# Row spreading for the bucketed windows moved from TensorE broadcasts to a DRAM round trip with SBUF row buffers, with the schedule shifted to suit

A Trainium2 kernel in raw Bass, reviewed for correctness before it was run.

## The reference

~~~python
import numpy as np
import jax
import jax.numpy as jnp
def _softmax(x, axis=-1):
    return jax.nn.softmax(x, axis=axis)
def _gelu(x):
    return jax.nn.gelu(x, approximate=True)
def _silu(x):
    return jax.nn.silu(x)
def _sigmoid(x):
    return jax.nn.sigmoid(x)
def _layernorm(x, axis=-1, eps=1e-05):
    m = jnp.mean(x, axis=axis, keepdims=True)
    v = jnp.var(x, axis=axis, keepdims=True)
    return (x - m) / jnp.sqrt(v + eps)
def _scatter_add(tgt, idx, src, axis=0):
    return tgt.at[idx].add(src)
def _segment_sum(src, seg, n):
    return jax.ops.segment_sum(src, seg, n)
kernel_name = 'mk_gnn_resnorm_d1_gnn_r16_bf87d7'
def setup_inputs(seed: int=0):
    np.random.seed(seed)
    _w = jnp.asarray
    def _rec_inputs():
        import jax
        import jax.numpy as jnp
        _gk = jax.random.key(seed)
        x = 0.0002542 + 0.9999 * jax.random.normal(jax.random.fold_in(_gk, 1), (6250, 128), jnp.float32)
        src = jax.random.randint(jax.random.fold_in(_gk, 2), (100000,), 0, 6250, jnp.int32)
        dst = jnp.minimum((6250 * jax.random.uniform(jax.random.fold_in(_gk, 3), (100000,)) ** 2.0).astype(jnp.int32), 99999)
        _o = jnp.argsort(dst, stable=True)
        src = src[_o]
        dst = dst[_o]
        edge_type_4 = jax.random.randint(jax.random.fold_in(_gk, 12), (100000,), 0, 4, jnp.int32)
        return (x, src, dst, edge_type_4)
    x, src, dst, edge_type_4 = _rec_inputs()
    def _L0_gnn_setup():
        import jax, jax.numpy as jnp
        import numpy as np
        N_NODES = 6250
        N_EDGES = 40000
        D = 128
        N_REL = 4
        N_LAYERS = 3
        def _rgcn_conv(x, edge_index, edge_type, W, root, bias):
            src, dst = (edge_index[0], edge_index[1])
            x_src = x[src]
            out = x @ root + bias
            for r in range(N_REL):
                mask = (edge_type == r).astype(x.dtype)
                s = jax.ops.segment_sum(x_src * mask[:, None], dst, num_segments=N_NODES)
                c = jax.ops.segment_sum(mask, dst, num_segments=N_NODES)
                mean = s / jnp.maximum(c, 1.0)[:, None]
                out = out + mean @ W[r]
            return out
        key = jax.random.key(seed)
        k = jax.random.split(key, 6)
        edge_index = jax.random.randint(k[0], (2, N_EDGES), 0, N_NODES, dtype=jnp.int32)
        edge_type = jax.random.randint(k[1], (N_EDGES,), 0, N_REL, dtype=jnp.int32)
        x_init = jax.random.normal(k[2], (N_NODES, D), dtype=jnp.float32)
        scale = 1.0 / np.sqrt(D)
        weights = jax.random.normal(k[3], (N_LAYERS, N_REL, D, D), dtype=jnp.float32) * scale
        roots = jax.random.normal(k[4], (N_LAYERS, D, D), dtype=jnp.float32) * scale
        biases = jax.random.normal(k[5], (N_LAYERS, D), dtype=jnp.float32) * 0.01
        return {'edge_index': edge_index, 'edge_type': edge_type, 'x_init': x_init, 'weights': weights, 'roots': roots, 'biases': biases}
    _L0_gnn_all = _L0_gnn_setup()
    _L0_gnn_in = {k: v for k, v in _L0_gnn_all.items() if k in ('weights', 'roots', 'biases')}
    del _L0_gnn_all
    return {'x': x, 'src': src, 'dst': dst, 'edge_type_4': edge_type_4, 'L0_gnn_weights': _L0_gnn_in['weights'], 'L0_gnn_roots': _L0_gnn_in['roots'], 'L0_gnn_biases': _L0_gnn_in['biases']}
def reference(x, src, dst, edge_type_4, L0_gnn_weights, L0_gnn_roots, L0_gnn_biases):
    import jax
    import jax.numpy as jnp
    def _L0_gnn_ref(edge_index, edge_type, x_init, weights, roots, biases):
        import jax, jax.numpy as jnp
        import numpy as np
        N_NODES = 6250
        N_EDGES = 40000
        D = 128
        N_REL = 4
        N_LAYERS = 3
        def _rgcn_conv(x, edge_index, edge_type, W, root, bias):
            src, dst = (edge_index[0], edge_index[1])
            x_src = x[src]
            out = x @ root + bias
            for r in range(N_REL):
                mask = (edge_type == r).astype(x.dtype)
                s = jax.ops.segment_sum(x_src * mask[:, None], dst, num_segments=N_NODES)
                c = jax.ops.segment_sum(mask, dst, num_segments=N_NODES)
                mean = s / jnp.maximum(c, 1.0)[:, None]
                out = out + mean @ W[r]
            return out
        x = x_init
        for l in range(N_LAYERS - 1):
            x = _rgcn_conv(x, edge_index, edge_type, weights[l], roots[l], biases[l])
            x = jax.nn.relu(x)
        x = _rgcn_conv(x, edge_index, edge_type, weights[-1], roots[-1], biases[-1])
        return x
    edge_index = jnp.stack([src, dst])
    x = _layernorm(x + _L0_gnn_ref(edge_index, edge_type_4, x, L0_gnn_weights, L0_gnn_roots, L0_gnn_biases), axis=-1)
    return x
_drawn_inputs = setup_inputs
def setup_inputs(seed=0):
    import zlib
    import numpy as np
    out = dict(_drawn_inputs(seed))
    spreads = {}
    factors = {'L0_gnn_biases': 7.639}
    for name, (base, spread) in spreads.items():
        noise = np.random.default_rng([zlib.crc32(name.encode()), seed]).standard_normal(out[name].shape)
        drawn = base * np.exp(spread * noise) if base else spread * noise
        out[name] = jnp.asarray(drawn.astype(out[name].dtype))
    for name, factor in factors.items():
        out[name] = (out[name] * factor).astype(out[name].dtype)
    return out
~~~

## The kernel before

This version passed the check below.

Parts that the change does not touch are left out, as marked.

~~~python
import itertools
import math
import numpy as np
import concourse.bass as bass
import concourse.mybir as mybir
from contextlib import ExitStack
F32 = mybir.dt.float32
I32 = mybir.dt.int32
U8 = mybir.dt.uint8
BF16 = mybir.dt.bfloat16
F16 = mybir.dt.float16
F32R = mybir.dt.float32r
ALU = mybir.AluOpType
ACT = mybir.ActivationFunctionType
AX = mybir.AxisListType
P = 128
D = 128
NR = 4
NL = 3
RW = 1024
FAR = 1000000
EPS = 1e-5
WINDOWS = (5, 13, 15)
DENSE, FOUR, BUCKET = 5, 4, 256
SPAN = 116
START_PE, START_POOL = 185.0, 90.0
STRAIGHT = 3
BANK = 4
REACH = 50, 68, 86, 128
STRIDES = 107, 122, 128
LAG, ENDING, BEHIND, SPREAD, TURN, EASE, ROWS = 12.0, 100.0, 20.0, 10.0, 6.0, 4.0, 1.5
CH, PIECE, TAHEAD, LATER = 4, 2, 4, 2
GATHER = 1.36, 1.25
LAST = 10
# ... lines 35 to 118 left out
def constants(N, E):
    pl = Plan(N, E)
    e = np.arange(P, dtype=np.float32)
    return {
        "c_ident": np.eye(P, dtype=np.float32),
        "c_iota": np.tile(e, (P, 1)),
# ... lines 125 to 128 left out
        "c_odd": np.tile(np.concatenate([odd_rows(c, np.float32) for c in pl.reaches]), (P, 1)),
        "c_odd16": np.tile(np.concatenate([odd_rows(NR * c, np.float16) for c in pl.strides]), (P, 1)),
        "c_irep": np.tile(np.repeat(np.arange(max([P] + [c * pl.NB for _, _, c in pl.win]), dtype=np.float16), 4), (P, 1)),
    }
def schedule(pl, R, first, spare):
    land = 2.5
    NPC = len(pl.pieces)
    NX = -(-pl.NB // 4)
    layers = []
    def cost(li, it):
# ... lines 139 to 143 left out
        if it[0] == "C":
            c, m = pl.win[it[1]][2], len(pl.pieces[it[2]])
            if it[1] in pl.built[li]:
                return m * (0.44 + 0.22 * c), 0.44 * m * c, 1.0 * m
            return m * 0.44, 0.0, 0.4 * m
        if it[0] == "T":
            return 0.3, 0.0, 0.0
        if it[0] in "BD":
            m, half = len(pl.duos[it[2]]), pl.shared[li]
            return (0.23 if it[0] == "B" else 0.46) * m, (0.45 if half else 0.36) * m, (0.3 if half else 0.44) * m
        return {"N": (0.0, 2.0, 0.0), "M": (0.0, 0.0, 0.0), "F": (0.0, 0.7, 0.0), "G": (0.9, 0.6, 0.0)}[it[0]]
    for li in range(NL):
        W, KH, sparse = pl.W[li], pl.KH[li], pl.sparse[li]
        NS = len(sparse)
# ... lines 158 to 174 left out
        for w in range(min(W, pl.D)):
            nxt = bins(w + 1) if w + 1 in pl.binned[li] else []
            many = len(nxt)
            for k in range(NPC):
                if li and w == 0 and k % 2 == 0:
                    dense.append(("X", li, k // 2))
                dense.append(("C", w, k))
                if k == 6 and w:
                    dense.append(("G", w - 1))
                while nxt and (many - len(nxt)) * (NPC - 6) < many * (k + 1):
                    dense.append(nxt.pop(0))
                if k == NPC - 4:
                    dense.append(("M", w))
                    if w + 1 in pl.binned[li]:
                        dense.append(("N", w + 1))
                if k == NPC - 2 and w + 1 == pl.D and w + 1 < W:
                    dense.append(("T", w + 1, 0))
            dense.append(("F", w))
        ND = len(pl.duos)
        for w in range(pl.D, W):
            nxt = bins(w + 1) if w + 1 in pl.binned[li] else []
            many = len(nxt)
            for k in range(ND):
# ... lines 198 to 200 left out
                    dense.append(("T", w + 1, 0))
                dense.append(("B", w, k))
                if k:
                    dense.append(("D", w, k - 1))
                if k == 3:
                    dense.append(("G", w - 1))
                while nxt and (many - len(nxt)) * (ND - 4) < many * (k + 1):
                    dense.append(nxt.pop(0))
                if k == ND - 3:
                    dense.append(("M", w))
                    if w + 1 in pl.binned[li]:
                        dense.append(("N", w + 1))
            dense += [("D", w, ND - 1), ("F", w)]
        dense.append(("G", W - 1))
        pace = max(1.0, (pool + sum(ntile) * gather - start - ENDING) / sum(max(cost(li, it)) for it in dense))
        due = start
        done, late = KH, list(range(KH))
        after = [min([c for c in range(1, W) if pl.need[pl.win[c][0]] > k], default=W) for k in late]
# ... lines 219 to 353 left out
def rgcn_kernel(nc, x, src, dst, typ, weights, roots, biases, c_ident, c_iota, c_tri, c_col, c_need,
                c_most, c_odd, c_odd16, c_irep, out):
    N, E = x.shape[0], src.shape[0]
    pl = Plan(N, E)
    NP, NG, NT, NB, NSL, TH = pl.NP, pl.NG, pl.NT, pl.NB, pl.NSL, pl.TH
    NT4 = NP * 8
    NW = NB * P + P
    NK = NR * N
    R = 9
    NS = 6
    SHEAD = 3
    YS = 4
    NO = 6
    NQ = 2
    AS = 3
    AF = 6
    TB = 3
    NZ = 4
    NPB = 2
    FULL = E // RW
    REST = E - FULL * RW
    EVEN = FULL // 16 * 16
    W = len(pl.win)
    NCH, NPC = len(pl.chunks), len(pl.pieces)
    NX = -(-NB // 4)
# ... lines 379 to 382 left out
    NN = len(sgroups)
# ... lines 384 to 386 left out
    KD = NR * pl.stride[0]
    assert set(pl.stride[:pl.D]) == {pl.stride[0]}
    DN, NKB, NQD, ND = pl.D, pl.NK, len(pl.quads), len(pl.duos)
    CUT = 4 * pl.win[DN - 1][1]
    SPARE = NB * P // 512
    FIRST = R + SPARE
    layers = schedule(pl, R, FIRST, SPARE)
    XT = list(range(4 * pl.win[pl.straight[0]][0], 4 * pl.win[pl.straight[-1]][1]))
    NXT = len(XT)
    xends = [4 * (pl.win[w][1] - pl.win[pl.straight[0]][0]) for w in pl.straight]
    xwin = [sum(j >= n for n in xends) for j in range(NXT)]
    NOX = 4
    XS = (0, 1, 5)
# ... lines 400 to 402 left out
    ta = tv = ny = 0
    for b in range(NX):
        ta += 1
        t_uses.append(("s_tA", ta))
    t_of, lasts = {}, []
    quad_no, duo_no, made = {}, {}, {}
    nd = na = 0
    by_dve = lambda li, it: pl.shared[li] and it[2] % 2 == 0
    for li, items in enumerate(layers):
        for n, it in enumerate(items):
            acc_at[li, n] = acc_total
            if it[0] == "A":
                for j, s in enumerate(it[1]):
# ... lines 416 to 420 left out
            elif it[0] == "C" and it[1] in pl.built[li]:
                for i in pl.pieces[it[2]]:
                    t_of[li, it, i] = len(t_uses)
                    ta += 1
                    t_uses.append(("s_tA", ta))
            elif it[0] == "T":
                t_of[li, it] = len(t_uses)
                quad_no[li, it[1], it[2]] = len(quad_no)
                nd, na = (nd + 1, na) if by_dve(li, it) else (nd, na + 1)
                made[li, it[1], it[2]] = ("s_ot", nd) if by_dve(li, it) else ("s_oa", na)
                t_uses.append(("s_ot", nd) if by_dve(li, it) else ("s_oz", na))
            elif it[0] == "B":
                t_of[li, it] = len(t_uses)
                duo_no[li, it[1], it[2]] = len(duo_no)
                t_uses.append(("s_gv", len(duo_no)))
            elif it[0] in "EY":
                t_of[li, ("E", it[1])] = len(t_uses)
# ... lines 438 to 482 left out
    with ctx:
        sb = lambda name, shape, dt=F32: ctx.enter_context(nc.sbuf_tensor(name, shape, dt))
        ps = lambda name, shape: ctx.enter_context(nc.psum_tensor(name, shape, F32))
        sem = lambda name: ctx.enter_context(nc.semaphore(name))
        ctx.enter_context(nc.allow_non_contiguous_dma("the biases and the rows' edges, one element a partition"))
        Y = [nc.dram_tensor(f"ytab{i}", [NK, D], F32).ap() for i in range(2)]
        h_dram = [x] + [nc.dram_tensor(f"hrows{li}", [N, D], F32).ap() for li in range(1, NL)]
        acc_dram = nc.dram_tensor("acc_dram", [(NB + 1) * P, D], F32).ap()
        NC = -(-(NK + P) // P)
        cnt_dram = nc.dram_tensor("cnt_dram", [NC * P, 1], F32).ap()
        w_dram = [nc.dram_tensor(f"w_dram{w}", [NR, pl.stride[w]], F32).ap() for w in range(W)]
        small_counts = [w > 0 and pl.win[w][2] <= 2 for w in range(DN)]
        a_dram = [nc.dram_tensor(f"a_dram{w}", [P, NB * KD], U8 if small_counts[w] else F16).ap() for w in range(DN)]
        kept = [g for g in range(NG) if g >= min(pl.G1[1:])]
        s_dram = {g: nc.dram_tensor(f"s_dram{g}", [P, 4 * (pl.reach[g] + 1)], F32).ap() for g in kept}
        stores, loads = {}, {}
        for n, (li, g) in enumerate(sgroups):
            if li == 0 and g in s_dram:
                stores[n] = 16 * (1 + sum(m % NS == n % NS for m in stores))
# ... lines 502 to 533 left out
        B = sb("node", [P, NW])
# ... lines 535 to 540 left out
        S = sb("S", [P, slot_at[NS]])
# ... lines 542 to 550 left out
        def weights_of(w):
            a = quarter(w)
            return cinvr[a:a + NR, w // 3, :] if w < DN else wt[a:a + NR, 0, (w - DN) // 3, :]
        cnt = sb("cnt", [NR, P])
        xidx = sb("xidx", [P, NXT], I32)
        nkey, nwc = sb("nkey", [P, NXT]), sb("nwc", [P, NXT])
        recr, reck = sb("recr", [P, NSL], F16), sb("reck", [P, NSL])
        WB = pl.WB
        OH = max(NO * (KD + 2) // 2 + NQ * 2 * P, 2 * 2 * 4 * P)
        PBW = 8 * P + 12 * max(width)
        vsize = max(NR * P + OH + NPB * PBW // 2, 4 * WB + 4 * TH + 4 * (NP + 2) + TH // 2)
        with nc.sbuf_tensor("V", [P, vsize], F32) as V:
            pass
# ... lines 564 to 592 left out
        RX = RW + 2
        early = 10 * RX + (scn + 1) // 2
        room = early + P + 2 * (NP + 2)
        KX = [NR * pl.stride[w] for w in pl.straight]
        tail_at, OX = room + NB * P, max(KX) + 2
        with nc.sbuf_tensor("rows", [P, tail_at + NOX * OX], F32) as U:
# ... lines 599 to 615 left out
        rep_of = lambda i: brep[:, 0:pl.span[i] * pl.parts[pl.phases[i][0]]].rearrange("p (b t) -> p b t", t=pl.span[i])
        xs = sb("xs", [P, 2, NB, D], F32R)
        with nc.sbuf_tensor("afull", [P, AF, PIECE, KD], F32R) as afull:
            pass
        gs = sb("gs", [P, 2, 2 * 2 * D], F32R)
        okb = sb("okb", [P, 6, NR * P + 2], F32R)
        over = 2 * 4 * D + 6 * (NR * P + 2)
        if over < AF * PIECE * KD:
            sb("afull_rest", [P, AF * PIECE * KD - over])
        over = max(over, AF * PIECE * KD)
        aring = sb("aring", [P, AS, CH, KD], F16)
        def counts(w, s):
            if small_counts[w]:
# ... lines 629 to 650 left out
            if j < in_w:
                return V[:, vfree + (j - in_s) * P:vfree + (j - in_s + 1) * P]
            if j < in_t:
                l, r = divmod(j - in_w, NR + 1)
                return wt[:, 1 + l, r, :] if r < NR else rt[:, 1 + l, :]
            return ring[:, ring_of[j] * P:(ring_of[j] + 1) * P]
        tbank = lambda u: (psT + psY)[u % TB]
        banks_of = lambda li, w: psC[pl.second[li][w]]
        names = ("s_e0 s_e1 s_e2 s_k0 s_k1 s_c s_x0 s_x1 s_x2 s_b s_w0 s_w1 s_fill s_idx s_dst s_tot s_prod s_end s_car s_aw s_vio "
                 "s_tp s_tev s_fl s_small s_sm s_st s_xt s_pb s_pc s_pv s_pu "
                 "s_ym s_rm s_yev s_rev s_tA s_tV s_S s_pe s_acc s_fin s_sq s_sd s_no s_v2 s_v3 "
                 "s_mask s_copy s_rep s_bd s_oh s_dn s_fd s_fp s_wd s_mb s_xa s_cv tSP tPE tACT tDVE tPOOL gd gp s_xw s_n1 "
                 "s_bt s_ot s_oa s_oz s_bg s_gv s_ok s_bdn s_xi s_xk s_xz s_xo s_xpe s_xe s_xg").split()
        q = {n: sem(n) for n in names}
        s_ring = [sem(f"s_ring{i}") for i in range(R)]
        s_spare = [sem(f"s_spare{i}") for i in range(SPARE)]
        s_xr = [sem(f"s_xr{i}") for i in range(NXT // 4)]
        s_yd = [sem(f"s_yd{i}") for i in range(YS)]
        s_hd = [sem(f"s_hd{i}") for i in range(YS)]
        s_as = [sem(f"s_as{i}") for i in range(AS)]
        s_so = [sem(f"s_so{i}") for i in range(NS)]
        s_si = [sem(f"s_si{i}") for i in range(NS)]
        s_z = [sem(f"s_z{i}") for i in range(NZ)]
        s_xs = [sem(f"s_xs{i}") for i in range(YS)]
        block = ctx.enter_context(nc.Block())
        base_ap = brow[:].rearrange("a h p -> a (h p)")
        base_col = lambda g: (g % 2) * NP + g // 2
        dview = dst.rearrange("(a e) -> a e", a=1)
        nxt0, nxt1 = min(8, NB - 3), min(20, NB - 2)
        row_parts = lambda m: [(a, b) for a, b in ((0, m // 16 * 16), (m // 16 * 16, m)) if b > a]
# ... lines 681 to 689 left out
        def sum_cols(e, li, it):
            bank, j, count = bank_of[li, it]
            if j == 0 and count:
                e.wait_ge(q["s_acc"], count)
            c = pl.reach[pl.sparse[li][it[1]]] if it[0] == "S" else pl.stride[it[1]]
            return part[bank][:, j * P:j * P + c]
        def t_free(e, u):
            if u >= TB:
                s, count = t_uses[u - TB]
                e.wait_ge(q[s], count)
        def store_y(e, li, k):
            n = y_no[li, k]
# ... lines 702 to 711 left out
        def y_stored(e, li):
            for s in range(YS):
                e.wait_ge(s_yd[s], sum(store_inc(n) for n in range(s, (li + 1) * NB, YS)))
        def h_stored(e, li):
            for s in range(YS):
                e.wait_ge(s_hd[s], sum(store_inc(n) for n in range(s, (li + 1) * NB, YS) if n >= NB))
        def a_view(w, k):
            ks = pl.chunks[k]
            return a_dram[w][:, ks[0] * KD:(ks[-1] + 1) * KD].rearrange("p (i c) -> p i c", c=KD)
        def load_rows(e, t, ap, s):
            e.dma_start(t[0:EVEN, :], ap[0:EVEN * RW].rearrange("(p j) -> p j", j=RW)).then_inc(s, 16)
        def load_tail(e, t, ap, s):
            if FULL > EVEN:
                e.dma_start(t[EVEN:FULL, :], ap[EVEN * RW:FULL * RW].rearrange("(p j) -> p j", j=RW)).then_inc(s, 16)
            if REST:
                e.dma_start(t[FULL:FULL + 1, 0:REST], ap[FULL * RW:E].rearrange("(a j) -> a j", a=1)).then_inc(s, 16)
        N_ROW = 16 * (1 + (FULL > EVEN) + (REST > 0))
        rowcol = dst[0:FULL * RW].rearrange("(p j) -> p j", j=RW)
        def sync_engine(e):
# ... lines 731 to 758 left out
            for k in range(NB):
                store_y(e, 0, k)
            e.wait_ge(q["s_xpe"], in_t)
            e.dma_start(wt[:, 1:3].rearrange("i l r o -> i (l r) o"), weights[1:3].rearrange("l r i o -> i (l r) o")).then_inc(q["s_w1"], 16)
            e.dma_start(rt[:, 1:3], roots[1:3].rearrange("l i o -> i l o")).then_inc(q["s_w1"], 16)
# ... lines 764 to 788 left out
        def sp_fast(e):
            last_piece = {cc: piece_no[li, ("C", w, min(2 * k + 1, NPC - 1))] for (li, w, k), cc in chunk_no.items()}
            def load_chunk(li, w, k):
                cc = chunk_no[li, w, k]
                if cc >= AS:
                    e.wait_ge(q["s_cv"], last_piece[cc - AS] + 1)
                    e.wait_ge(s_as[cc % AS], 16 * (cc // AS))
                e.dma_start(counts(w, cc % AS)[:, 0:len(pl.chunks[k]), :], a_view(w, k)).then_inc(s_as[cc % AS], 16)
# ... lines 797 to 806 left out
                first = g - pl.sparse[0][0]
                e.wait_ge(s_so[first % NS], stores[first])
                if n - NS in stores:
                    e.wait_ge(s_so[n % NS], stores[n - NS])
                e.wait_ge(q["s_pe"], n - NS + 1)
                e.dma_start(slot(n), s_dram[g]).then_inc(s_si[n % NS], 16)
            y_stored(e, 0)
            for n in range(min(YS, NX)):
                x_load(n)
            for li, items in enumerate(layers):
                order = [(w, k) for w in range(min(pl.W[li], DN)) if w not in pl.built[li] for k in range(NCH)]
                if li:
                    before = chunk_no[li, 0, 0]
# ... lines 820 to 856 left out
                for it in items:
# ... lines 858 to 876 left out
                            for b in range(min(NZ - 1, len(lasts))):
                                z_load(b)
                    elif it[0] == "N":
                        w = it[1]
                        e.wait_ge(q["s_n1"], w + 1)
                        e.dma_start(w_dram[w], weights_of(w)[:, 0:pl.stride[w]]).then_inc(q["s_wd"], 16)
                    elif it[0] == "M":
                        w = it[1]
                        f = f_no[li, ("F", w)]
                        e.wait_ge(q["s_wd"], 16 * (w + 1))
                        if f:
                            e.wait_ge(q["s_fp"], f)
                        e.dma_start(ms[:, 0:NR * pl.stride[w]], w_dram[w].rearrange("r c -> (r c)").partition_broadcast(P)).then_inc(q["s_mb"], 16)
                    elif it[0] == "C":
# ... lines 891 to 893 left out
                        if w in pl.built[li] and piece_no[li, it] == last_piece[cc]:
                            e.wait_ge(q["s_cv"], last_piece[cc] + 1)
                            e.dma_start(a_view(w, k), counts(w, cc % AS)[:, 0:len(pl.chunks[k]), :]).then_inc(s_as[cc % AS], 16)
                        while li and order and last_piece[chunk_no[li, 0, 0] + loaded - AS] <= piece_no[li, it] + TAHEAD:
# ... lines 898 to 926 left out
        AHEAD = min(FIRST, sbase[1])
# ... lines 928 to 935 left out
        def gather(e, n):
# ... lines 937 to 939 left out
            elif spare_of(n) is None and taken_by[place_of(n)]:
                e.wait_ge(q["s_xpe"], taken_by[place_of(n)])
            for i, t in enumerate(tiles[g]):
                m = rows_of[t]
# ... lines 944 to 946 left out
        def gpsimd_engine(e):
# ... lines 948 to 954 left out
            e.wait_ge(q["s_fill"], 1)
            e.wait_ge(q["s_xi"], 1)
            for j in range(NXT):
                if ring_of.get(j, headed) < headed:
# ... lines 959 to 1037 left out
        def tensor_engine(e):
# ... lines 1039 to 1055 left out
            NPH = len(pl.phases)
# ... lines 1057 to 1112 left out
        def pe_straight(e, a, b):
            for j in range(a, b):
# ... lines 1115 to 1118 left out
                if first and v > 1:
                    e.wait_ge(q["s_xe"], v - 1)
                if j % 4 == 0:
                    e.wait_ge(s_xr[j // 4], 64)
                e.wait_ge(q["s_xo"], j + 1)
                e.matmul(xbank[v][:, 0:KX[v]], x_row(j), okx[j % NOX][:, 0:KX[v]], start=first, stop=(j == xends[v] - 1)
                         ).then_inc(q["s_xpe"], 1)
        def pe_turned(e, v):
            e.wait_ge(q["s_xe"], v + 1)
            for r in range(NR):
                c = pl.stride[pl.straight[v]]
                last = e.matmul(psRB[:, v * P:v * P + c], wt[:, 0, r, :], xe[v][:, r * c:(r + 1) * c], start=(r == 0), stop=(r == NR - 1))
            last.then_inc(q["s_xg"], 1)
        def pe_fast(e):
            e.wait_ge(q["s_tev"], 4)
# ... lines 1134 to 1136 left out
            for li, items in enumerate(layers):
                for pos, it in enumerate(items):
# ... lines 1139 to 1157 left out
                    elif it[0] == "Y":
                        pe_block(e, li + 1, it[1])
                    elif it[0] == "H":
                        pe_rows(e, li + 1, it[1])
                    elif it[0] == "C":
                        pe_chunk(e, li, it)
                    elif it[0] == "T":
                        pe_spread(e, li, it)
                    elif it[0] == "B":
                        pe_pick(e, li, it)
                    elif it[0] == "D":
                        pe_sums(e, li, it)
                    elif it[0] == "G":
                        f = f_no[li, ("F", it[1])]
# ... lines 1172 to 1184 left out
                        last.then_inc(q["s_fin"], 1)
        def pe_bins(e, w, g):
            a, b, _ = pl.win[w]
            n, v = width[w], g % NPB
            if g == a and w:
                e.wait_ge(q["s_n1"], w)
                li = [li for li in range(NL) if w in pl.binned[li]][0]
                taken = [v for v in range(pl.W[li]) if pl.second[li][v]]
                if taken:
                    e.wait_ge(q["s_fd"], f_no[li, ("F", taken[-1])] + 1)
            e.wait_ge(q["s_pb"], g + 1)
            e.wait_ge(q["s_pv"], g + 1)
            for i in range(4):
# ... lines 1198 to 1204 left out
        def pe_chunk(e, li, it):
# ... lines 1206 to 1217 left out
            def dense(slot, i, t_at, ends):
                m = bw[i]
                a = afull[0:m, slot, i % PIECE, :]
                if built:
                    e.wait_ge(q["s_tA"], t_uses[t_at][1])
                for s in range(2):
                    last = e.matmul(bank[:, 0:KD], xs[0:m, s, i, :], a, start=(i == 0 and s == 0), stop=(i == NB - 1 and s == 1))
                if ends:
                    last.then_inc(q["s_dn"], 1)
            if not built:
                e.wait_ge(q["s_cv"], cc + 1)
                for i in ks:
                    dense(slot, i, None, i == ks[-1])
# ... lines 1231 to 1241 left out
                    dense(*behind.pop(0))
            while kc == NPC - 1 and behind:
                dense(*behind.pop(0))
        def bank_free(e, li, w):
            last = [v for v in range(w) if pl.second[li][v] == pl.second[li][w]]
            e.wait_ge(q["s_fd"], f_no[li, ("F", last[-1])] + 1 if last else wbase[li])
        def pe_spread(e, li, it):
            _, w, k = it
            u = t_of[li, it]
            e.wait_ge(q["s_n1"], w + 1)
            t_free(e, u)
            for j, b in enumerate(pl.quads[k]):
                o = pl.slot0[w] + b
                last = e.matmul(tbank(u)[:, j * P:(j + 1) * P], recr[:, o:o + 1].to_broadcast([P, P]), ident16[:],
                                start=True, stop=True)
            last.then_inc(q["s_bt"], 1)
        def pe_pick(e, li, it):
            _, w, k = it
            u, n = t_of[li, it], quad_no[li, w, k // 2]
            t_free(e, u)
            s, count = made[li, w, k // 2]
            e.wait_ge(q[s], count)
            for j, b in enumerate(pl.duos[k]):
                o = (b % 4) * P
                blocks = [i for i in (2 * b, 2 * b + 1) if i < NB]
                for i in blocks:
                    m = bw[i]
                    last = e.matmul(tbank(u)[:, j * 2 * D:(j + 1) * 2 * D], oT[0:m, n % 2, i % 2, o:o + P], xs[0:m, :, i, :],
                                    start=(i == blocks[0]), stop=(i == blocks[-1]))
            last.then_inc(q["s_bg"], 1)
        def pe_sums(e, li, it):
            _, w, k = it
            n, c = duo_no[li, w, k], NR * pl.stride[w]
            if k == 0:
                bank_free(e, li, w)
            e.wait_ge(q["s_gv"], n + 1)
            e.wait_ge(q["s_ok"], n + 1)
            for j, b in enumerate(pl.duos[k]):
                for s in range(2):
                    o = (2 * j + s) * D
                    last = e.matmul(banks_of(li, w)[:, 0:c], gs[:, n % 2, o:o + D], okb[:, n % 3 * 2 + j, 0:c],
                                    start=(b == 0 and s == 0), stop=(b == NKB - 1 and s == 1))
            last.then_inc(q["s_bdn"], 1)
        def act_out(e, li, k):
            n = y_no[li, k]
# ... lines 1287 to 1294 left out
        def act_rows(e, li, k):
# ... lines 1296 to 1298 left out
            e.activation(B[:, P * k:P * k + bw[k]], psY[1][:, 0:bw[k]], ACT.Identity,
                         bias=bt[:, li:li + 1]).then_inc(q["s_rev"], 1)
        layouts = [(pl.span[i], pl.parts[p[0]]) for i, p in enumerate(pl.phases)]
        fresh = [i for i in range(2, len(layouts)) if layouts[i] != layouts[i - 1]]
        def slot_free(e, n):
            if n > 1:
                last = [v for (l, w, k), v in duo_no.items() if quad_no[l, w, k // 2] == n - 2][-1]
                e.wait_ge(q["s_bg"], last + 1)
        def scalar_engine(e):
            e.dma_start(ident[:], c_ident).then_inc(q["s_c"], 16)
# ... lines 1309 to 1325 left out
            for b in range(NX):
                n = min(4 * P, N - 4 * P * b)
                e.wait_ge(q["s_rm"], min(4 * b + 4, NB))
                e.activation(B[:, 4 * P * b:4 * P * b + n], psY[b % 2][:, 0:n], ACT.Identity,
                             bias=bt[:, 0:1]).then_inc(q["s_rev"], min(4, NB - 4 * b))
            def repeated(i):
                if i > 1:
                    e.wait_ge(q["s_tot"], i)
                m = pl.parts[pl.phases[i][0]]
                e.activation(rep_of(i), iota[:, 0:m].unsqueeze(2).to_broadcast([P, m, pl.span[i]]), ACT.Copy).then_inc(q["s_rep"], 1)
            def copied(i):
                n = pl.span[i] * pl.parts[pl.phases[i][0]]
# ... lines 1338 to 1340 left out
            def x_apart(j):
                if j >= NOX:
                    e.wait_ge(q["s_xpe"], j - NOX + 1)
                k = KX[xwin[j]]
                e.activation(run3(okx[j % NOX][:, 0:k + 1]), keys_of[k // NR], ACT.Abs, bias=nkey[:, j:j + 1]).then_inc(q["s_xz"], 1)
            def x_ones(a, b):
                x_apart(a)
                for j in range(a, b):
                    if j + 1 < b:
                        x_apart(j + 1)
                    e.wait_ge(q["s_xz"], j + 1)
                    o = okx[j % NOX][:, 0:KX[xwin[j]]]
                    e.activation(o, o, ACT.Relu, bias=wc[:, XT[j]:XT[j] + 1], scale=nwc[:, j:j + 1]).then_inc(q["s_xo"], 1)
            def x_out(v):
                e.wait_ge(q["s_xpe"], xends[v])
                e.activation(xe[v], xbank[v][:, 0:KX[v]], ACT.Copy).then_inc(q["s_xe"], 1)
            assert fresh == [2, 3] and len(pl.phases) == 4
            e.wait_ge(q["s_aw"], 1)
            repeated(1)
            e.wait_ge(q["s_xk"], 1)
            x_ones(0, 2)
            copied(1)
# ... lines 1363 to 1375 left out
        def act_fast(e):
# ... lines 1377 to 1382 left out
                for i in range(4):
                    t = 4 * g + i
                    last = e.activation(pbc(v, n)[:, n:2 * n, i], pbe(v, n)[:, :, i], ACT.Copy, scale=val1[:, t:t + 1])
                last.then_inc(q["s_pv"], 1)
            def apart(li, it):
                n, m = quad_no[li, it[1], it[2]], len(pl.quads[it[2]])
                e.wait_ge(q["s_bt"], n + 1)
                slot_free(e, n)
                for b in range(2):
                    last = e.activation(oT[:, n % 2, b, 0:m * P], tbank(t_of[li, it])[:, 0:m * P], ACT.Abs, bias=dumpc[:, 4 + b:5 + b])
                last.then_inc(q["s_oz"], 1)
                e.wait_ge(q["s_oz"], made[li, it[1], it[2]][1])
                e.activation(oT[:, n % 2, 0:2, 0:m * P], oT[:, n % 2, 0:2, 0:m * P], ACT.Relu, bias=dumpc[:, 6:7], scale=-1.0
                             ).then_inc(q["s_oa"], 1)
            values(0)
            lb, spread = 0, None
            for li, items in enumerate(layers):
                order = [it for it in items if it[0] == "C"]
                turned = set()
                def turn(it):
# ... lines 1403 to 1407 left out
                    if n == cbase[li] and dbase[li]:
                        e.wait_ge(q["s_bdn"], dbase[li])
                    e.wait_ge(s_as[cc % AS], 16 * (cc // AS + 1))
                    e.wait_ge(q["s_dn"], n - AF + 1)
                    e.activation(afull[:, n % AF, 0:m, :], counts(it[1], cc % AS)[:, o:o + m, :], ACT.Copy).then_inc(q["s_cv"], 1)
                def handle(it):
                    nonlocal lb
# ... lines 1415 to 1417 left out
                    else:
                        m = len(it[1])
                        e.wait_ge(q["s_sq"], lb + 1)
                        e.activation(sd[:, 0:m], mv[:, 0:m, 1], ACT.Sqrt, bias=epst[:, 0:1]).then_inc(q["s_sd"], 1)
                        lb += 1
                held, widened = None, 0
                for pos, it in enumerate(items):
# ... lines 1425 to 1440 left out
                    elif it[0] == "B":
                        n, m = duo_no[li, it[1], it[2]], len(pl.duos[it[2]])
                        e.wait_ge(q["s_bg"], n + 1)
                        if n > 1:
                            e.wait_ge(q["s_bdn"], n - 1)
                        e.activation(gs[:, n % 2, 0:2 * D * m], tbank(t_of[li, it])[:, 0:2 * D * m], ACT.Copy).then_inc(q["s_gv"], 1)
                        if spread:
                            if not by_dve(*spread):
# ... lines 1449 to 1452 left out
                    elif it[0] == "F" and it[1] + 1 == DN and it[1] + 1 < pl.W[li]:
                        if not by_dve(*spread):
                            e.wait_ge(q["s_dn"], piece_no[li, ("C", it[1], NPC - 1)] + 1)
                            apart(*spread)
                        spread = None
# ... lines 1458 to 1462 left out
                    elif it[0] == "C" and it[1] in pl.built[li]:
# ... lines 1464 to 1469 left out
                        if n >= AF:
                            e.wait_ge(q["s_dn"], n - AF + 1)
                        for j, i in enumerate(pl.pieces[kc]):
                            u = t_of[li, it, i]
                            e.wait_ge(q["s_bd"], of_block[w, i] + c)
                            e.activation(afull[:, n % AF, j, :], tbank(u)[:, 0:KD], ACT.Copy).then_inc(q["s_tA"], 1)
                        if cc >= AS:
                            e.wait_ge(s_as[cc % AS], 16 * (cc // AS))
                        e.wait_ge(q["s_tA"], t_uses[u][1])
                        e.activation(counts(w, cc % AS)[:, half:half + m, :], afull[:, n % AF, 0:m, :], ACT.Copy).then_inc(q["s_cv"], 1)
                if held:
                    handle(held)
        def x_parts(e, it):
# ... lines 1483 to 1485 left out
            if l:
                e.wait_ge(q["s_dn"], cbase[l])
                if dbase[l]:
                    e.wait_ge(q["s_bg"], dbase[l])
            else:
                e.wait_ge(q["s_vio"], 1)
# ... lines 1492 to 1495 left out
        def vector_engine(e):
# ... lines 1497 to 1641 left out
            UNIT = 4096
            e.wait_ge(q["s_e2"], 16 * N_E2)
            e.tensor_scalar(odd, a_typ, 1, None, ALU.bitwise_and)
            H = RW // 2
# ... lines 1646 to 1718 left out
            NPH = len(pl.phases)
# ... lines 1720 to 1749 left out
        def dve_fast(e):
# ... lines 1751 to 1767 left out
            def add(li, sums):
                for i, it in enumerate(sums):
                    g = sgroups[sbase[li] + it[1]][1] if it[0] == "S" else pl.win[it[1]][0]
                    if it[0] == "Z":
                        e.wait_ge(q["s_xg"], len(pl.straight))
                    v = e.value_load(base_ap[0:1, base_col(g):base_col(g) + 1], min_val=0, max_val=NW - P)
                    if i == 0:
# ... lines 1775 to 1826 left out
            def last_stage(b, it):
# ... lines 1828 to 1835 left out
                last.then_inc(q["s_tV"], 1)
                e.wait_ge(q["s_tV"], t_uses[u][1])
                if b:
                    e.wait_ge(q["s_sd"], b)
# ... lines 1840 to 1864 left out
                link(e.tensor_tensor(cnt[:, 0:1], cnt[:, 0:1], cf4[:, g % 2, g // 2:g // 2 + 1], ALU.max))
                link(e.scalar_tensor_tensor(cnt[:], psB[0:NR, 3 * P:4 * P], 1.0, cnt[:], ALU.max, ALU.max))
                link(e.reciprocal(weights_of(w), cnt[:]))
                e.sem_inc(q["s_n1"], 1)
            def compare(li, it):
                n, m = quad_no[li, it[1], it[2]], len(pl.quads[it[2]])
                e.wait_ge(q["s_bt"], n + 1)
                slot_free(e, n)
                for b in range(2):
                    last = e.tensor_scalar(oT[:, n % 2, b, 0:m * P], tbank(t_of[li, it])[:, 0:m * P], dumpc[:, 2 + b:3 + b], None,
                                           ALU.is_equal)
                last.then_inc(q["s_ot"], 1)
            duos = [(w, k) for _, w, k in duo_no]
            def keys(n):
                w, k = duos[n]
                if n > 2:
                    e.wait_ge(q["s_bdn"], n - 2)
                for j, b in enumerate(pl.duos[k]):
                    at = pl.slot0[w] + b
                    c = pl.stride[w]
                    last = e.tensor_scalar(run3(okb[:, n % 3 * 2 + j, 0:NR * c + 1]), keys_of[c], reck[:, at:at + 1], None, ALU.is_equal)
                last.then_inc(q["s_ok"], 1)
            for n in range(SHEAD):
                build(n)
            y_stored(e, 0)
            e.wait_ge(q["s_xpe"], in_w)
            bins(0)
            lb, pending, spread = 0, None, None
            for li, items in enumerate(layers):
                for pos, it in enumerate(items):
# ... lines 1895 to 1904 left out
                    elif it[0] == "P":
                        if it[2] + 1 < pl.G1[-1]:
                            bins(it[2] + 1)
                        ahead(li, pos)
                    elif it[0] == "N":
                        take(it[1])
                    elif it[0] == "C" and it[1] in pl.built[li]:
                        onehots(first_of[it, "end"])
                    elif it[0] == "R":
                        k = it[1]
                        e.wait_ge(q["s_acc"], added(li, pos))
                        b = B[:, P * k:P * k + bw[k]]
                        e.tensor_scalar(b, b, 0.0, None, ALU.max).then_inc(q["s_xt"], 1)
# ... lines 1918 to 1923 left out
                    elif it[0] == "F":
# ... lines 1925 to 1927 left out
                        if w < DN:
                            e.wait_ge(q["s_dn"], piece_no[li, ("C", w, NPC - 1)] + 1)
                        else:
                            e.wait_ge(q["s_bdn"], duo_no[li, w, ND - 1] + 1)
                        e.wait_ge(q["s_mb"], 16 * (f + 1))
                        o = ms[:, 0:NR * pl.stride[w]]
# ... lines 1934 to 2107 left out
_INS = ["x", "src", "dst", "edge_type_4", "L0_gnn_weights", "L0_gnn_roots", "L0_gnn_biases"]
def kernel(**inputs):
# ... lines 2110 to 2115 left out
    for name, a in given.items():
        arrays[f"in_{name}"] = a
        args.append(nc.dram_tensor(f"in_{name}", a.shape, mybir.dt.from_np(a.dtype), kind="ExternalInput").ap())
    o = nc.dram_tensor("out_0", given["x"].shape, F32, kind="ExternalOutput").ap()
# ... lines 2120 to 2123 left out
~~~

## The change

The bucketed windows need each bucket's record row on all 128 partitions, and the old code made it with one broadcast matmul per bucket into the shared transpose banks. The new code transposes a window's records once on TensorE. VectorE copies the result to `rect`, SP stores it in `r_dram`, and SP reads four rows at a time back with a partition broadcast into a ring of SBUF buffers. Binning and the `N` step come earlier so that a new `K` step and the DRAM trip finish before the next window. This takes the spread off TensorE and frees a use of `tbank` per quad.

~~~diff
--- before.py
+++ after.py
@@ -146,9 +146,11 @@
             if it[1] in pl.built[li]:
                 return m * (0.44 + 0.22 * c), 0.44 * m * c, 1.0 * m
             return m * 0.44, 0.0, 0.4 * m
         if it[0] == "T":
-            return 0.3, 0.0, 0.0
+            return 0.0, 0.0, 0.0
+        if it[0] == "K":
+            return 0.1, 0.3, 0.0
         if it[0] in "BD":
             m, half = len(pl.duos[it[2]]), pl.shared[li]
             return (0.23 if it[0] == "B" else 0.46) * m, (0.45 if half else 0.36) * m, (0.3 if half else 0.44) * m
         return {"N": (0.0, 2.0, 0.0), "M": (0.0, 0.0, 0.0), "F": (0.0, 0.7, 0.0), "G": (0.9, 0.6, 0.0)}[it[0]]
@@ -180,14 +182,17 @@
                     dense.append(("X", li, k // 2))
                 dense.append(("C", w, k))
                 if k == 6 and w:
                     dense.append(("G", w - 1))
-                while nxt and (many - len(nxt)) * (NPC - 6) < many * (k + 1):
+                sooner = 4 if w + 1 == pl.D else 0
+                while nxt and (many - len(nxt)) * (NPC - 6 - sooner) < many * (k + 1):
                     dense.append(nxt.pop(0))
                 if k == NPC - 4:
                     dense.append(("M", w))
-                    if w + 1 in pl.binned[li]:
-                        dense.append(("N", w + 1))
+                if k == NPC - 4 - sooner and w + 1 in pl.binned[li]:
+                    dense.append(("N", w + 1))
+                if k == NPC - 7 and sooner and w + 1 in pl.binned[li]:
+                    dense.append(("K", w + 1))
                 if k == NPC - 2 and w + 1 == pl.D and w + 1 < W:
                     dense.append(("T", w + 1, 0))
             dense.append(("F", w))
         ND = len(pl.duos)
@@ -203,14 +208,16 @@
                 if k:
                     dense.append(("D", w, k - 1))
                 if k == 3:
                     dense.append(("G", w - 1))
-                while nxt and (many - len(nxt)) * (ND - 4) < many * (k + 1):
+                while nxt and (many - len(nxt)) * (ND - 6) < many * (k + 1):
                     dense.append(nxt.pop(0))
                 if k == ND - 3:
                     dense.append(("M", w))
-                    if w + 1 in pl.binned[li]:
-                        dense.append(("N", w + 1))
+                if k == ND - 5 and w + 1 in pl.binned[li]:
+                    dense.append(("N", w + 1))
+                if k == ND - 4 and w + 1 in pl.binned[li]:
+                    dense.append(("K", w + 1))
             dense += [("D", w, ND - 1), ("F", w)]
         dense.append(("G", W - 1))
         pace = max(1.0, (pool + sum(ntile) * gather - start - ENDING) / sum(max(cost(li, it)) for it in dense))
         due = start
@@ -405,8 +412,10 @@
         ta += 1
         t_uses.append(("s_tA", ta))
     t_of, lasts = {}, []
     quad_no, duo_no, made = {}, {}, {}
+    read, row_place = [], []
+    NRB = 3
     nd = na = 0
     by_dve = lambda li, it: pl.shared[li] and it[2] % 2 == 0
     for li, items in enumerate(layers):
         for n, it in enumerate(items):
@@ -423,13 +432,14 @@
                     t_of[li, it, i] = len(t_uses)
                     ta += 1
                     t_uses.append(("s_tA", ta))
             elif it[0] == "T":
-                t_of[li, it] = len(t_uses)
                 quad_no[li, it[1], it[2]] = len(quad_no)
                 nd, na = (nd + 1, na) if by_dve(li, it) else (nd, na + 1)
                 made[li, it[1], it[2]] = ("s_ot", nd) if by_dve(li, it) else ("s_oa", na)
-                t_uses.append(("s_ot", nd) if by_dve(li, it) else ("s_oz", na))
+                read.append(("s_ot", nd) if by_dve(li, it) else ("s_oz", na))
+                at = NRB if (it[1], it[2]) == (pl.D, 0) else sum(p < NRB for p in row_place) % NRB
+                row_place.append(at)
             elif it[0] == "B":
                 t_of[li, it] = len(t_uses)
                 duo_no[li, it[1], it[2]] = len(duo_no)
                 t_uses.append(("s_gv", len(duo_no)))
@@ -491,8 +501,9 @@
         NC = -(-(NK + P) // P)
         cnt_dram = nc.dram_tensor("cnt_dram", [NC * P, 1], F32).ap()
         w_dram = [nc.dram_tensor(f"w_dram{w}", [NR, pl.stride[w]], F32).ap() for w in range(W)]
         small_counts = [w > 0 and pl.win[w][2] <= 2 for w in range(DN)]
+        r_dram = {w: nc.dram_tensor(f"r_dram{w}", [pl.parts[w] * P], F16).ap() for w in range(DN, W)}
         a_dram = [nc.dram_tensor(f"a_dram{w}", [P, NB * KD], U8 if small_counts[w] else F16).ap() for w in range(DN)]
         kept = [g for g in range(NG) if g >= min(pl.G1[1:])]
         s_dram = {g: nc.dram_tensor(f"s_dram{g}", [P, 4 * (pl.reach[g] + 1)], F32).ap() for g in kept}
         stores, loads = {}, {}
@@ -553,8 +564,10 @@
             return cinvr[a:a + NR, w // 3, :] if w < DN else wt[a:a + NR, 0, (w - DN) // 3, :]
         cnt = sb("cnt", [NR, P])
         xidx = sb("xidx", [P, NXT], I32)
         nkey, nwc = sb("nkey", [P, NXT]), sb("nwc", [P, NXT])
+        rect = sb("rect", [pl.NK, P], F16)
+        rowb_first = sb("rowb_first", [P, 4 * P], F16)
         recr, reck = sb("recr", [P, NSL], F16), sb("reck", [P, NSL])
         WB = pl.WB
         OH = max(NO * (KD + 2) // 2 + NQ * 2 * P, 2 * 2 * 4 * P)
         PBW = 8 * P + 12 * max(width)
@@ -618,9 +631,10 @@
         with nc.sbuf_tensor("afull", [P, AF, PIECE, KD], F32R) as afull:
             pass
         gs = sb("gs", [P, 2, 2 * 2 * D], F32R)
         okb = sb("okb", [P, 6, NR * P + 2], F32R)
-        over = 2 * 4 * D + 6 * (NR * P + 2)
+        rowb = sb("rowb", [P, NRB, 4 * P], F16)
+        over = 2 * 4 * D + 6 * (NR * P + 2) + NRB * 2 * P
         if over < AF * PIECE * KD:
             sb("afull_rest", [P, AF * PIECE * KD - over])
         over = max(over, AF * PIECE * KD)
         aring = sb("aring", [P, AS, CH, KD], F16)
@@ -653,15 +667,17 @@
             if j < in_t:
                 l, r = divmod(j - in_w, NR + 1)
                 return wt[:, 1 + l, r, :] if r < NR else rt[:, 1 + l, :]
             return ring[:, ring_of[j] * P:(ring_of[j] + 1) * P]
+        spread_rows = lambda n: rowb[:, row_place[n]] if row_place[n] < NRB else rowb_first[:]
+        spread_landed = lambda n: (s_row[row_place[n]], 16 * (1 + row_place[:n].count(row_place[n])))
         tbank = lambda u: (psT + psY)[u % TB]
         banks_of = lambda li, w: psC[pl.second[li][w]]
         names = ("s_e0 s_e1 s_e2 s_k0 s_k1 s_c s_x0 s_x1 s_x2 s_b s_w0 s_w1 s_fill s_idx s_dst s_tot s_prod s_end s_car s_aw s_vio "
                  "s_tp s_tev s_fl s_small s_sm s_st s_xt s_pb s_pc s_pv s_pu "
                  "s_ym s_rm s_yev s_rev s_tA s_tV s_S s_pe s_acc s_fin s_sq s_sd s_no s_v2 s_v3 "
                  "s_mask s_copy s_rep s_bd s_oh s_dn s_fd s_fp s_wd s_mb s_xa s_cv tSP tPE tACT tDVE tPOOL gd gp s_xw s_n1 "
-                 "s_bt s_ot s_oa s_oz s_bg s_gv s_ok s_bdn s_xi s_xk s_xz s_xo s_xpe s_xe s_xg").split()
+                 "s_kt s_kc s_rd s_ot s_oa s_oz s_bg s_gv s_ok s_bdn s_xi s_xk s_xz s_xo s_xpe s_xe s_xg").split()
         q = {n: sem(n) for n in names}
         s_ring = [sem(f"s_ring{i}") for i in range(R)]
         s_spare = [sem(f"s_spare{i}") for i in range(SPARE)]
         s_xr = [sem(f"s_xr{i}") for i in range(NXT // 4)]
@@ -670,8 +686,9 @@
         s_as = [sem(f"s_as{i}") for i in range(AS)]
         s_so = [sem(f"s_so{i}") for i in range(NS)]
         s_si = [sem(f"s_si{i}") for i in range(NS)]
         s_z = [sem(f"s_z{i}") for i in range(NZ)]
+        s_row = [sem(f"s_row{i}") for i in range(NRB + 1)]
         s_xs = [sem(f"s_xs{i}") for i in range(YS)]
         block = ctx.enter_context(nc.Block())
         base_ap = brow[:].rearrange("a h p -> a (h p)")
         base_col = lambda g: (g % 2) * NP + g // 2
@@ -809,8 +826,23 @@
                 if n - NS in stores:
                     e.wait_ge(s_so[n % NS], stores[n - NS])
                 e.wait_ge(q["s_pe"], n - NS + 1)
                 e.dma_start(slot(n), s_dram[g]).then_inc(s_si[n % NS], 16)
+            def rows_in(li, it):
+                _, w, k = it
+                n, m = quad_no[li, w, k], len(pl.quads[k])
+                last = [j for j in range(n) if row_place[j] == row_place[n]]
+                if last:
+                    s, count = read[last[-1]]
+                    e.wait_ge(q[s], count)
+                if (w, k) == (DN, 1):
+                    piece = piece_no[li, ("C", DN - 1, NPC - 1)] + 1
+                    e.wait_ge(q["s_dn"], piece)
+                    if DN - 1 in pl.built[li]:
+                        e.wait_ge(q["s_cv"], piece)
+                e.wait_ge(q["s_rd"], 16 * (w - DN + 1))
+                a = pl.quads[k][0] * P
+                e.dma_start(spread_rows(n)[:, 0:m * P], r_dram[w][a:a + m * P].partition_broadcast(P)).then_inc(spread_landed(n)[0], 16)
             y_stored(e, 0)
             for n in range(min(YS, NX)):
                 x_load(n)
             for li, items in enumerate(layers):
@@ -879,8 +911,14 @@
                     elif it[0] == "N":
                         w = it[1]
                         e.wait_ge(q["s_n1"], w + 1)
                         e.dma_start(w_dram[w], weights_of(w)[:, 0:pl.stride[w]]).then_inc(q["s_wd"], 16)
+                    elif it[0] == "K":
+                        w = it[1]
+                        e.wait_ge(q["s_kc"], w - DN + 1)
+                        e.dma_start(r_dram[w].rearrange("(b p) -> b p", p=P), rect[:]).then_inc(q["s_rd"], 16)
+                    elif it[0] == "T":
+                        rows_in(li, it)
                     elif it[0] == "M":
                         w = it[1]
                         f = f_no[li, ("F", w)]
                         e.wait_ge(q["s_wd"], 16 * (w + 1))
@@ -1160,10 +1198,10 @@
                     elif it[0] == "H":
                         pe_rows(e, li + 1, it[1])
                     elif it[0] == "C":
                         pe_chunk(e, li, it)
-                    elif it[0] == "T":
-                        pe_spread(e, li, it)
+                    elif it[0] == "K":
+                        pe_turn_records(e, it[1])
                     elif it[0] == "B":
                         pe_pick(e, li, it)
                     elif it[0] == "D":
                         pe_sums(e, li, it)
@@ -1187,8 +1225,10 @@
             a, b, _ = pl.win[w]
             n, v = width[w], g % NPB
             if g == a and w:
                 e.wait_ge(q["s_n1"], w)
+                if w > DN:
+                    e.wait_ge(q["s_kc"], w - DN)
                 li = [li for li in range(NL) if w in pl.binned[li]][0]
                 taken = [v for v in range(pl.W[li]) if pl.second[li][v]]
                 if taken:
                     e.wait_ge(q["s_fd"], f_no[li, ("F", taken[-1])] + 1)
@@ -1244,18 +1284,12 @@
                 dense(*behind.pop(0))
         def bank_free(e, li, w):
             last = [v for v in range(w) if pl.second[li][v] == pl.second[li][w]]
             e.wait_ge(q["s_fd"], f_no[li, ("F", last[-1])] + 1 if last else wbase[li])
-        def pe_spread(e, li, it):
-            _, w, k = it
-            u = t_of[li, it]
+        def pe_turn_records(e, w):
+            n, o = pl.NK, pl.slot0[w]
             e.wait_ge(q["s_n1"], w + 1)
-            t_free(e, u)
-            for j, b in enumerate(pl.quads[k]):
-                o = pl.slot0[w] + b
-                last = e.matmul(tbank(u)[:, j * P:(j + 1) * P], recr[:, o:o + 1].to_broadcast([P, P]), ident16[:],
-                                start=True, stop=True)
-            last.then_inc(q["s_bt"], 1)
+            e.matmul(psB[0:n, 2 * P:3 * P], recr[:, o:o + n], ident16[:], start=True, stop=True).then_inc(q["s_kt"], 1)
         def pe_pick(e, li, it):
             _, w, k = it
             u, n = t_of[li, it], quad_no[li, w, k // 2]
             t_free(e, u)
@@ -1385,12 +1419,12 @@
                     last = e.activation(pbc(v, n)[:, n:2 * n, i], pbe(v, n)[:, :, i], ACT.Copy, scale=val1[:, t:t + 1])
                 last.then_inc(q["s_pv"], 1)
             def apart(li, it):
                 n, m = quad_no[li, it[1], it[2]], len(pl.quads[it[2]])
-                e.wait_ge(q["s_bt"], n + 1)
+                e.wait_ge(*spread_landed(n))
                 slot_free(e, n)
                 for b in range(2):
-                    last = e.activation(oT[:, n % 2, b, 0:m * P], tbank(t_of[li, it])[:, 0:m * P], ACT.Abs, bias=dumpc[:, 4 + b:5 + b])
+                    last = e.activation(oT[:, n % 2, b, 0:m * P], spread_rows(n)[:, 0:m * P], ACT.Abs, bias=dumpc[:, 4 + b:5 + b])
                 last.then_inc(q["s_oz"], 1)
                 e.wait_ge(q["s_oz"], made[li, it[1], it[2]][1])
                 e.activation(oT[:, n % 2, 0:2, 0:m * P], oT[:, n % 2, 0:2, 0:m * P], ACT.Relu, bias=dumpc[:, 6:7], scale=-1.0
                              ).then_inc(q["s_oa"], 1)
@@ -1867,12 +1901,12 @@
                 link(e.reciprocal(weights_of(w), cnt[:]))
                 e.sem_inc(q["s_n1"], 1)
             def compare(li, it):
                 n, m = quad_no[li, it[1], it[2]], len(pl.quads[it[2]])
-                e.wait_ge(q["s_bt"], n + 1)
+                e.wait_ge(*spread_landed(n))
                 slot_free(e, n)
                 for b in range(2):
-                    last = e.tensor_scalar(oT[:, n % 2, b, 0:m * P], tbank(t_of[li, it])[:, 0:m * P], dumpc[:, 2 + b:3 + b], None,
+                    last = e.tensor_scalar(oT[:, n % 2, b, 0:m * P], spread_rows(n)[:, 0:m * P], dumpc[:, 2 + b:3 + b], None,
                                            ALU.is_equal)
                 last.then_inc(q["s_ot"], 1)
             duos = [(w, k) for _, w, k in duo_no]
             def keys(n):
@@ -1907,8 +1941,14 @@
                             bins(it[2] + 1)
                         ahead(li, pos)
                     elif it[0] == "N":
                         take(it[1])
+                    elif it[0] == "K":
+                        j = it[1] - DN
+                        e.wait_ge(q["s_kt"], j + 1)
+                        if j:
+                            e.wait_ge(q["s_rd"], 16 * j)
+                        e.tensor_copy(rect[:], psB[0:pl.NK, 2 * P:3 * P]).then_inc(q["s_kc"], 1)
                     elif it[0] == "C" and it[1] in pl.built[li]:
                         onehots(first_of[it, "end"])
                     elif it[0] == "R":
                         k = it[1]
~~~

## The check

The check is the build for the chip, then a run in the instruction-level simulator with its race detector on. The run must end, and the outputs must be finite and agree with the reference within bounds. The ways it can end:

A. it passes
B. a data race: two accesses to the same memory (SBUF, PSUM or DRAM) that nothing orders, a PSUM bank conflict among them
C. a semaphore race: a wait that different increments can meet, or an increment or clear that is not ordered with a wait and can change what the wait sees
D. deadlock or hang: instructions wait on each other for ever, whether the build finds the cycle, the simulator stops, or the run times out
E. NaN or inf turns up in an output or on the way
F. wrong values: finite, but they differ from the reference by more than the check allows
G. a read of memory that was never written or still holds another tile's data, or an access out of bounds
H. the build refuses the kernel: no space, an operand or instruction that the hardware rules do not allow, or a check of the builder such as low-precision accumulation
I. the chip stops the program with an error

## The review, before the run

Sizes: N = 6250 gives NB = 49. Blocks are taken as `2 * b, 2 * b + 1`, so NK = 25, which gives 7 quads and 13 duos (ND = 13). `WINDOWS = (5, 13, 15)` with five dense windows appears to mean that windows 5..12 are binned in layer 1 and 13..14 in layer 2.

**Transpose and layout.** `recr[:, o:o + n]` against `ident16` gives `out[b, e] = recr[e, o + b]`, the row the old broadcast produced. Both f16 copies are exact. `r_dram` viewed as `(b p) -> b p` matches `rect` if `pl.parts[w]` is NK. Safe.

**psB.** PE writes `psB[0:n, 2P:3P]` after `s_n1 >= w + 1`, so `take` has finished reading. The next window's bins wait `s_kc >= w - DN`, which is exactly the previous window's copy. The start flag clears no open group, because these bins are finished and the next ones have not begun. Window 13 waits for 8, and windows 5..12 give 8. Safe, provided binning leaves columns 256..383 alone.

**rect and s_rd.** The copy for window index j waits `s_rd >= 16 * j`, so only one store is ever in flight on that semaphore. `rows_in` waits `16 * (w - DN + 1)`. Later T steps repeat a level SP has already seen. Safe.

**Row buffers.** Each place has its own `s_row`, and reuse waits on `read[last[-1]]`. `rowb` lies over `afull`. The first ring write, (DN, 1), waits `s_dn`, and also `s_cv` if that window is built. The next layer's first write of `afull` waits `s_bdn` for all sums, which lies behind every compare. `rowb` is 3*512 f16 = 768 words, which matches `NRB * 2 * P`. Safe.

**Deadlock.** P, N, K, T follow list order on PE, DVE and SP, and each wait points to an earlier item. `s_bt` has no remaining use in the shown code. No cycle found.

**Space.** `rect` and `rowb_first` add 1280 bytes per partition. Whether they fit cannot be seen.

**s_wd, the place that deserves the least trust.** N(w) on SP stores the weights with `.then_inc(q["s_wd"], 16)`. M(w) reads them back after `e.wait_ge(q["s_wd"], 16 * (w + 1))`, a running count on one semaphore.

Before, M(w) stood at `ND - 3` and N(w + 1) was appended right after it. When M(w) waited, only stores 0..w had been issued, so the count could mean only one thing.

Now N(w + 1) is at `ND - 5` (k = 8) and M(w) is still at `ND - 3` (k = 10). Take M(5) in layer 1:
- It waits for 96.
- SP last saw 80, at M(4).
- Store 5 was issued in window 4, and store 6 has just been issued in window 5.
- Both add 16, and no shown wait on SP asks for store 5's own increment before store 6 is issued.
- So 80 plus store 6's 16 makes 96. A mix of partial increments does so too.

The new waits do not close this. `s_kc` and `s_rd` are raised for `rect`, not by the weights' stores, and `s_n1` only says that `take` ran. The Trainium skill's DMA page says that DMAs from one queue do not complete in order, and that two in flight on one semaphore can satisfy a wait for the first.

The same holds for M(6)..M(11) in layer 1 and M(13) in layer 2. M(4) in layer 1 also follows N(5), but its 80 was seen in layer 0, so it is safe. M(12) in layer 2 is safe for the same reason.

In simulated time store 5 is a whole window old, so values would probably be right. A detector that reasons by order rather than by time should object to the wait. It could instead report the read of `w_dram` as a data race. The kernel's `s_as`, `s_row` and `s_si` keep one semaphore per slot in flight.

Chances: A 18%, B 9%, C 61%, D 4%, E 1%, F 2%, G 1%, H 4%, I 0%.

Forecast: C

## The result

The version failed with a semaphore race.

~~~text
SemaphoreRace: SP (I-1211) waits for semaphore $155 s_wd >= 96, which can be met by SP (I-1146) (incremented it to 96) and also by SP (I-1198) (incremented it to 112): on hardware the wait may pass after either.
~~~

## The repair

A later version passed the same check. Against the failing version:

~~~diff
--- before.py
+++ after.py
@@ -180,22 +180,22 @@
             for k in range(NPC):
                 if li and w == 0 and k % 2 == 0:
                     dense.append(("X", li, k // 2))
                 dense.append(("C", w, k))
                 if k == 6 and w:
                     dense.append(("G", w - 1))
                 sooner = 4 if w + 1 == pl.D else 0
                 while nxt and (many - len(nxt)) * (NPC - 6 - sooner) < many * (k + 1):
                     dense.append(nxt.pop(0))
-                if k == NPC - 4:
+                if k == NPC - 4 - sooner:
                     dense.append(("M", w))
-                if k == NPC - 4 - sooner and w + 1 in pl.binned[li]:
-                    dense.append(("N", w + 1))
+                    if w + 1 in pl.binned[li]:
+                        dense.append(("N", w + 1))
                 if k == NPC - 7 and sooner and w + 1 in pl.binned[li]:
                     dense.append(("K", w + 1))
                 if k == NPC - 2 and w + 1 == pl.D and w + 1 < W:
                     dense.append(("T", w + 1, 0))
             dense.append(("F", w))
         ND = len(pl.duos)
         for w in range(pl.D, W):
             nxt = bins(w + 1) if w + 1 in pl.binned[li] else []
             many = len(nxt)
@@ -205,22 +205,22 @@
                 elif k == ND - 1 and w + 1 < W:
                     dense.append(("T", w + 1, 0))
                 dense.append(("B", w, k))
                 if k:
                     dense.append(("D", w, k - 1))
                 if k == 3:
                     dense.append(("G", w - 1))
                 while nxt and (many - len(nxt)) * (ND - 6) < many * (k + 1):
                     dense.append(nxt.pop(0))
-                if k == ND - 3:
+                if k == ND - 5:
                     dense.append(("M", w))
-                if k == ND - 5 and w + 1 in pl.binned[li]:
-                    dense.append(("N", w + 1))
+                    if w + 1 in pl.binned[li]:
+                        dense.append(("N", w + 1))
                 if k == ND - 4 and w + 1 in pl.binned[li]:
                     dense.append(("K", w + 1))
             dense += [("D", w, ND - 1), ("F", w)]
         dense.append(("G", W - 1))
         pace = max(1.0, (pool + sum(ntile) * gather - start - ENDING) / sum(max(cost(li, it)) for it in dense))
         due = start
         done, late = KH, list(range(KH))
         after = [min([c for c in range(1, W) if pl.need[pl.win[c][0]] > k], default=W) for k in late]
         ready, row_at = [], 0.0
~~~

## Which parts matter

Each of these was run through the same check:

- only the part of the repair at lines 189 to 192 (from `if k == NPC - 4:`) of the failing version: failed with a semaphore race, as before
- only the part of the repair at lines 214 to 217 (from `if k == ND - 3:`) of the failing version: passed the check

## Why

The fault is the order of two schedule items against one running count.

On SP, item N(w) stores a window's weights with `e.dma_start(w_dram[w], weights_of(w)[:, 0:pl.stride[w]]).then_inc(q["s_wd"], 16)`. Item M(w) broadcasts them back into `ms` after `e.wait_ge(q["s_wd"], 16 * (w + 1))`. Taken alone, that wait shows that store w has landed only if store w + 1 has not been issued when SP reaches it.

Before the change, both items sat under `if k == ND - 3:`, with M(w) appended first and N(w + 1) second. SP therefore waited for store w before it issued store w + 1. The change left M(w) at `ND - 3` and moved N(w + 1) to `if k == ND - 5 and w + 1 in pl.binned[li]:`. In the bucketed loop SP now issues store w + 1 two duos before it waits for store w.

The message gives the numbers. The wait for 96 is 16 * (5 + 1), so it belongs to M(5). I-1146 took the count to 96, which makes it store 5. I-1198 took it to 112, which makes it store 6. I-1211, the wait, comes after both.

SP had last seen 80, from M(4). From 80, either store's 16 brings the count to 96. No shown wait on SP after store 5 asks for that store's own increment of `s_wd` before store 6 is issued: `s_n1`, `s_kc` and `s_rd` are raised for the weights being computed and for `rect`, not by the store into `w_dram`.

The repair puts M(w) and N(w + 1) back under one condition, M first, in both loops. The separate runs decide between the two parts:
- The part in the bucketed loop, under `if k == ND - 5:`, passes alone.
- The part in the dense loop, under `if k == NPC - 4 - sooner:`, fails alone with a semaphore race as before.

The bucketed part is a cure and does not merely silence the check. SP again waits for store w before it issues store w + 1, so a count of 16 * (w + 1) has one meaning. N stays at its earlier place, so the lead for the K step is kept. M moves earlier with it, but still waits on `s_fp` before it overwrites `ms`.

The dense part was not needed to pass. A likely reason is that N(5) is placed in window 4 only in the layer that bins window 5. If that is layer 1, SP has already waited for 80 at M(4) of layer 0, so the repeated wait in layer 1 can learn nothing new. The lines that fill `pl.binned` are left out, so this is inference. The dense part still restores the same order there.

The transpose on PE, `rect`, `r_dram`, the `rowb` ring and the `s_row` semaphores have nothing to do with the fault. They are unchanged between the failing and the passing version.

The tool names only M(5). By the same code, other bucketed windows whose successor is binned in the same layer have the same order, but no run shows them one by one.

## On a chip

The wait on `s_wd` alone would not show it: the Trainium skill's DMA page says that DMAs on one queue need not complete in order, and that two in flight on one semaphore were seen on trn2 to release a wait early; by its rule for SP DMAs, a store from 4 partitions uses at most 4 engines, so each store adds at least 12 at once, and 80 + 12 + 12 already exceeds 96. Store 5 is also issued about a window earlier, and nothing was run on a chip.

## The review in hindsight

The review was right in letter, place and arithmetic. The deciding step was comparing the new positions: "Now N(w + 1) is at `ND - 5` (k = 8) and M(w) is still at `ND - 3` (k = 10)". It then worked out the first affected window: "80 plus store 6's 16 makes 96". The tool named the same wait for 96 and the same two stores.

It also looked for another wait that might close the gap, and rejected `s_kc`, `s_rd` and `s_n1` with a reason for each.

Its remark that M(4) in layer 1 is safe because "its 80 was seen in layer 0" fits the runs, since the bucketed part of the repair passed without the dense part. That remark, and the list M(6)..M(11) and M(13), rest on a split of `pl.binned` that the review inferred from `WINDOWS`. It said "appears" once and treated the split as settled afterwards. The verdict did not depend on the exact split.

## What to carry to other kernels

When a schedule item that issues a DMA is moved earlier, find every wait on that DMA's semaphore and check whether the move carries the issue past the wait for the previous DMA. When more than one transfer may be in flight on one semaphore, a count below the total of all those issued does not say which of them has landed. For this fault, either keep the issuing engine's wait for transfer n before its issue of transfer n + 1, as the repair does, or give each transfer in flight its own semaphore, as the skill's DMA page advises.
